# A change to a kernel

A Trainium2 kernel in raw Bass. Each change is traced through the code before it is run; then its result is given, and at the end why.

## The inputs

The reference program's inputs, by name, type and shape:

~~~text
L0_attn_a_x: float32 [8, 256, 128]
L0_attn_a_Wr: float32 [128, 128]
L0_attn_a_Wk: float32 [128, 128]
L0_attn_a_Wv: float32 [128, 128]
L0_attn_a_Wo: float32 [128, 128]
L0_attn_a_decay: float32 [128]
L0_attn_a_ln_w: float32 [128]
L0_attn_b_rotation_params: float32 [16, 8]
L0_attn_b_entangle_params: float32 [16, 8]
L0_ffn_gate_w: float32 [128, 8]
L0_ffn_gate_b: float32 [8]
L0_ffn_w1: float32 [8, 128, 256]
L0_ffn_b1: float32 [8, 256]
L0_ffn_w2: float32 [8, 256, 128]
L0_ffn_b2: float32 [8, 128]
L1_attn_a_time_decay: float32 [16, 1]
L1_attn_a_time_first: float32 [16, 1]
L1_attn_a_time_mix: float32 [1, 1, 128]
L1_attn_a_Wk: float32 [128, 128]
L1_attn_a_Wv: float32 [128, 128]
L1_attn_a_Wr: float32 [128, 128]
L1_attn_a_Wo: float32 [128, 128]
L1_attn_b_A_log: float32 [128, 16]
L1_attn_b_W_xdt: float32 [64, 128]
L1_attn_b_b_xdt: float32 [64]
L1_attn_b_W_dt: float32 [128, 64]
L1_attn_b_b_dt: float32 [128]
L1_attn_b_W_B: float32 [16, 128]
L1_attn_b_b_B: float32 [16]
L1_attn_b_W_C: float32 [16, 128]
L1_attn_b_b_C: float32 [16]
L1_attn_b_D: float32 [128]
L1_ffn_gamma: float32 [128]
L1_ffn_beta: float32 [128]
L1_ffn_w_q: float32 [2048, 128]
L1_ffn_keys: float32 [8, 32, 2, 128]
L1_ffn_key_in: float32 [1024, 128]
L1_ffn_key_out: float32 [1024, 128]
~~~

## The kernel

This version passes the check below. Parts that the changes do not touch are left out, as marked.

~~~python
import concourse.bass as bass
from concourse import mybir
from contextlib import ExitStack
F32 = mybir.dt.float32
F32R = mybir.dt.float32r
BF16 = mybir.dt.bfloat16
F16 = mybir.dt.float16
U32 = mybir.dt.uint32
ALU = mybir.AluOpType
ACT = mybir.ActivationFunctionType
AX = mybir.AxisListType
B, T, D = 8, 256, 128
N = B * T
NT = N // 128
CW = 512
NC = N // CW
BPC = CW // T
HEADS, HD = 16, 8
E, HID, TOPE = 8, 256, 2
HT = HID // 128
NS, DTR = 16, 64
PH, NK = 8, 32
TOPK = 8
NE = NK * NK
ET = NE // 128
LN_EPS, RMS_EPS, BN_EPS = 1e-5, 1e-6, 1e-5
W_STEP, W_ROWS = 32, 96
SPLITS = 7
(V_ROT, V_ENT, V_MIX, V_BDT, V_D, V_GAMMA, V_BETA, V_BXDT, V_BBC) = range(9)
def chunk(c, w=CW):
# ... lines 31 to 92 left out
def high_part(e, dst, src):
    return e.tensor_scalar(dst.bitcast(U32), src.bitcast(U32), CUT, CUT, ALU.logical_shift_right, ALU.logical_shift_left)
def product(e, out, w, x, start=True, stop=True):
    pairs = ((0, 0), (0, 1), (1, 0))
    for i, (a, b) in enumerate(pairs):
        mm = e.matmul(out, w[a], x[b], start=start and i == 0, stop=stop and i == len(pairs) - 1)
    return mm
class Kit:
    pass
def phase(nc, k):
    ctx = ExitStack()
    made = ctx.enter_context
    sems = []
    def clear():
        nc.clear_and_free_semaphores(sems)
        nc.all_engine_barrier()
    ctx.callback(clear)
    def sb(name, shape, dt=F32):
        return made(nc.sbuf_tensor(f"{name}_{k.stage}", shape, dt))
    def sem(name):
        sems.append(nc.alloc_semaphore(name=f"{name}_{k.stage}"))
        return sems[-1]
# ... lines 115 to 121 stand in the diff
    kr = t["L1_ffn_keys"].rearrange("(g h) n p c -> g (h n) p c", g=2)
    for g in range(2):
        e.dma_start(raw.keys[:, g, :, :], kr[g]).then_inc(raw.keys_loaded, 16)
    e.dma_start(raw.wq[:, :, :], t["L1_ffn_w_q"].rearrange("(s p) d -> p s d", p=128)).then_inc(raw.keys_loaded, 16)
    e.dma_start(k.key_out[:, :, :], t["L1_ffn_key_out"].rearrange("(s p) d -> p s d", p=128)).then_inc(raw.rest_loaded, 16)
    e.dma_start(k.gate_w[:, :], t["L0_ffn_gate_w"]).then_inc(raw.rest_loaded, 16)
    e.dma_start(k.gate_b[:, :], t["L0_ffn_gate_b"].rearrange("(n a) -> n a", a=1)).then_inc(raw.rest_loaded, 16)
    e.dma_start(k.A[:, :], t["L1_attn_b_A_log"]).then_inc(raw.rest_loaded, 16)
    def row(v, lo, n):
        return raw.small[v:v + 1, 0, lo:lo + n]
    for v, name in ((V_BDT, "L1_attn_b_b_dt"), (V_D, "L1_attn_b_D"), (V_GAMMA, "L1_ffn_gamma"), (V_BETA, "L1_ffn_beta")):
        e.dma_start(row(v, 0, D), t[name].rearrange("(a n) -> a n", a=1)).then_inc(raw.small_loaded, 16)
    for v, name in ((V_ROT, "L0_attn_b_rotation_params"), (V_ENT, "L0_attn_b_entangle_params")):
        e.dma_start(row(v, 0, D), t[name].rearrange("(o h) d -> o (h d)", o=1)).then_inc(raw.small_loaded, 16)
    e.dma_start(row(V_MIX, 0, D), t["L1_attn_a_time_mix"].rearrange("a b n -> (a b) n")).then_inc(raw.small_loaded, 16)
# ... lines 137 to 139 left out
    e.dma_start(raw.small[32:32 + E * HT, 0, :], t["L0_ffn_b1"].rearrange("e (s p) -> (e s) p", p=128)).then_inc(raw.small_loaded, 16)
# ... lines 141 to 143 left out
    e.dma_start(raw.small[NS:2 * NS, 3, :], t["L1_attn_b_W_C"]).then_inc(raw.small_loaded, 16)
    for r, name in ((32, "L1_attn_a_time_first"), (64, "L1_attn_a_time_decay")):
        e.dma_start(raw.by_head[r:r + 1, :], t[name].rearrange("h a -> a h")).then_inc(raw.small_loaded, 16)
    for s in range(0, W_ROWS, W_STEP):
        e.dma_start(k.b2[s:s + E, :], t["L0_ffn_b2"]).then_inc(raw.rest_loaded, 16)
class Raw:
    def __init__(self, sb, sem):
        self.w0, self.vec0 = sb("w0_nat", [128, 4, 128]), sb("vec_nat", [2, 128])
        self.w0_loaded = sem("w0_loaded")
        self.w = sb("w_nat", [128, 4, 128])
        self.key_in = sb("key_in_nat", [128, ET, D])
        self.keys = sb("keys_nat", [128, 2, 2, 128])
# ... lines 156 to 162 stand in the diff
def copy_groups(e, engine, k, groups, which, packed, done):
    for g in which:
        e.wait_ge(packed, g + 1)
        dst = groups[g]
        src = k.bank[g][:, :]
        if len(dst.shape) == 3:
            src = src.rearrange("p (a n) -> p a n", a=dst.shape[1])
        if engine == "scalar":
            e.activation(dst, src, ACT.Copy).then_inc(done, 1)
        else:
            e.tensor_copy(dst, src).then_inc(done, 1)
def setup(nc, k, t, raw):
    ctx, sb, sem = phase(nc, k)
    with ctx:
        xin = sb("xin", [128, NT, D])
# ... lines 178 to 181 left out
        with nc.Block() as block:
# ... lines 183 to 195 left out
            def _(e):
                e.memset(k.ident[:, :], 0.0).then_inc(filled, 1)
                e.memset(k.mean[:, :], 1.0 / D).then_inc(filled, 1)
# ... lines 199 to 208 left out
                e.tensor_tensor(k.centre[:, :], k.ident[:, :], k.mean[:, :], ALU.subtract).then_inc(const, 1)
# ... lines 210 to 214 left out
            def _(e):
                e.wait_ge(const, 1)
                for c in range(NC):
                    e.wait_ge(load_x[c], 16)
                    for j in range(4):
                        mm = e.transpose(k.bank[c][:, j * 128:(j + 1) * 128], xin[:, 4 * c + j, :], k.ident[:, :])
                    mm.then_inc(packed, 1)
# ... lines 222 to 224 left out
def prepare(nc, k, raw):
    ctx, sb, sem = phase(nc, k)
    with ctx:
# ... lines 228 to 235 left out
        with nc.Block() as block:
# ... lines 237 to 243 left out
            def _(e):
                e.wait_ge(raw.keys_loaded, 16 * 4)
                e.wait_ge(raw.w_loaded, 16 * 4)
                for g in range(len(groups)):
# ... lines 248 to 250 left out
                    for j in range(4):
                        mm = e.transpose(k.bank[g][:, j * 128:(j + 1) * 128], sources[g][j], k.ident[:, :])
                    mm.then_inc(packed, 1)
                e.wait_ge(copied, 1)
                for p in range(2):
                    for h in range(PH):
                        s = p * PH + h
                        mm = e.matmul(k.bank[7][:, s * NK:(s + 1) * NK], raw.wq[:, s, :],
                                      keysT[:, p, h * NK:(h + 1) * NK], start=True, stop=True)
                mm.then_inc(multiplied, 1)
            @block.scalar
            def _(e):
                copy_groups(e, "scalar", k, groups, range(1, len(groups), 2), packed, copied_act)
                e.wait_ge(multiplied, 1)
                e.activation(k.M[:, :], k.bank[7][:, :], ACT.Copy).then_inc(copied_act, 1)
# ... lines 266 to 275 left out
def store(nc, k, out):
    ctx, sb, sem = phase(nc, k)
    with ctx:
        xout = sb("xout", [128, NT, D])
        turned, copied, stored = sem("turned"), sem("copied"), sem("stored")
        outr = out.rearrange("b (s p) d -> p (b s) d", p=128)
        with nc.Block() as block:
            @block.tensor
            def _(e):
                for c in range(NC):
                    for j in range(4):
                        mm = e.transpose(k.bank[c][:, j * 128:(j + 1) * 128],
                                         k.xT[:, (4 * c + j) * 128:(4 * c + j + 1) * 128], k.ident[:, :])
                    mm.then_inc(turned, 1)
# ... lines 290 to 301 left out
def decay_attention(nc, k, t, raw):
    ctx, sb, sem = phase(nc, k)
    with ctx:
        ln = Norm(k, sem, "a0")
        dec = sb("dec", [128, 1])
        keep = sb("keep", [128, CW])
        scale = sb("scale", [128, T])
        first = sb("first", [128, T])
        clipm = sb("clipm", [128, CW])
        ksb, sr, y, ysq = sb("ksb", [128, N]), sb("sr", [128, N]), sb("y", [128, N]), sb("ysq", [128, N])
        kv = sb("kv", [128, 2, CW])
        kvm = sb("kvm", [128, 2, CW])
        state = sb("state", [128, 2, CW])
        rst2, yn = sb("rst2", [128, 2, CW]), sb("yn", [128, 2, CW])
# ... lines 316 to 322 stand in the diff
                e.wait_ge(w_cut, 1)
# ... lines 324 to 332 stand in the diff
            @block.tensor
            def _(e):
                ln.pe(e)
                e.wait_ge(raw.w0_loaded, 16 * 6)
                for j in range(4):
                    e.transpose(k.bank[7][:, j * 128:(j + 1) * 128], raw.w0[:, j, :], k.ident[:, :])
                e.transpose(k.bank[6][:, 0:2], raw.vec0[:, :], k.ident[0:2, 0:2]).then_inc(w_turned, 1)
                e.wait_ge(w_ready, 3)
                for c in range(NC):
                    e.wait_ge(ln.z_ready, c + 1)
                    if c >= 1:
                        e.wait_ge(r_ready, c)
# ... lines 345 to 361 left out
            def _(e):
                ln.act(e)
                e.wait_ge(w_ready, 1)
                e.activation(dec[:, :], k.vec0[:, 0:1], ACT.Sigmoid).then_inc(dec_ready, 1)
                for c in range(NC):
                    e.wait_ge(proj, 3 * c + 1)
                    e.activation(ksb[:, chunk(c)], k.bank[5][:, :], ACT.Copy).then_inc(k_ready, 1)
                    e.wait_ge(proj, 3 * c + 3)
                    e.activation(sr[:, chunk(c)], k.bank[4][:, :], ACT.Sigmoid).then_inc(r_ready, 1)
                for c in range(NC):
                    e.wait_ge(y_ready, c + 1)
                    e.activation(ysq[:, chunk(c)], y[:, chunk(c)], ACT.Square).then_inc(ysq_ready, 1)
                e.preload_act_table_set("natural_log_exp_and_others")
                for c in range(NC):
                    e.wait_ge(ms_ready, c + 1)
                    e.activation(k.logv[:, c % 2, :], k.bank[2 + c % 2][:, :], ACT.Ln,
                                 bias=k.eps_rms[:, 0:1]).then_inc(lg_ready, 1)
                    e.wait_ge(lg_ready, c + 1)
# ... lines 380 to 387 stand in the diff
                e.wait_ge(w_turned, 1)
                e.tensor_copy(k.vec0[:, :], k.bank[6][:, 0:2]).then_inc(w_ready, 1)
                e.tensor_copy(k.w0T[:, :, :], k.bank[7][:, :].rearrange("p (a n) -> p a n", a=4)).then_inc(w_ready, 1)
                e.wait_ge(w_ready, 2)
                e.tensor_scalar(k.w0T[:, 3, :], k.w0T[:, 3, :], k.vec0[:, 1:2], None, ALU.mult).then_inc(w_ready, 1)
                e.memset(first[:, :], 0.0).then_inc(prep, 1)
                e.wait_ge(prep, 1)
                e.memset(first[:, 0:1], 1.0).then_inc(prep, 1)
                e.wait_ge(dec_ready, 1)
                e.memset(keep[:, :], 1.0).then_inc(prep, 1)
                e.tensor_scalar(dec[:, :], dec[:, :], 1e-7, None, ALU.max).then_inc(prep, 1)
                e.wait_ge(prep, 4)
                e.tensor_scalar(keep[:, :], keep[:, :], dec[:, 0:1], None, ALU.mult).then_inc(prep, 1)
                e.wait_ge(prep, 5)
                e.tensor_tensor_scan(scale[:, :], keep[:, 0:T], first[:, :], 0.0, ALU.mult, ALU.add).then_inc(prep, 1)
                e.wait_ge(prep, 6)
                for b in range(BPC):
                    e.tensor_scalar(clipm[:, b * T:(b + 1) * T], scale[:, :], 1e10, 1.0, ALU.mult, ALU.min).then_inc(prep, 1)
                    e.memset(keep[:, b * T:b * T + 1], 0.0).then_inc(prep, 1)
                e.wait_ge(prep, 6 + 2 * BPC)
# ... lines 408 to 414 stand in the diff
                    e.tensor_tensor(kv[:, c % 2, :], k.bank[6][:, :], ksb[:, chunk(c)], ALU.mult).then_inc(kv_ready, 1)
                    e.wait_ge(kv_ready, c + 1)
                    e.tensor_tensor(kvm[:, c % 2, :], kv[:, c % 2, :], clipm[:, :], ALU.mult).then_inc(step, 1)
                    e.wait_ge(step, 2 * c + 1)
                    e.tensor_tensor_scan(state[:, c % 2, :], keep[:, :], kvm[:, c % 2, :], 0.0,
                                         ALU.mult, ALU.add).then_inc(step, 1)
                    e.wait_ge(step, 2 * c + 2)
                    e.wait_ge(r_ready, c + 1)
                    e.tensor_tensor(y[:, chunk(c)], state[:, c % 2, :], sr[:, chunk(c)], ALU.mult).then_inc(y_ready, 1)
                    if c == 0:
                        experts_apart()
# ... lines 426 to 435 left out
def mixture(nc, k):
    ctx, sb, sem = phase(nc, k)
    with ctx:
        ln = Norm(k, sem, "moe")
        top, shifted, ex = sb("top", [128, NT]), sb("shifted", [128, NT, E]), sb("ex", [128, NT, E])
        total, best = sb("total", [128, NT]), sb("best", [128, NT, 8])
        best_i, best_f = sb("best_i", [128, NT, 8], U32), sb("best_f", [128, NT, 8])
        picked, picked2 = sb("picked", [128, NT, E]), sb("picked2", [128, NT, E])
        wts = sb("wts", [128, NT, E])
        part16 = sb("part16", [128, 2, NT, E], BF16)
        part = sb("part", [128, NT, W_ROWS])
        partT, partT16 = sb("partT", [W_ROWS, N]), sb("partT16", [W_ROWS, N], BF16)
        pick = sb("pick", [W_ROWS, E, 128], BF16)
# ... lines 449 to 462 stand in the diff
        def wait(e, s, v):
            if not (isinstance(v, int) and v <= 0):
                e.wait_ge(s, v)
        def every_chunk(e, body):
            body(0)
            with e.Fori(1, NC - 1) as c:
                body(c)
            body(NC - 1)
        with nc.Block() as block:
            @block.gpsimd
            def _(e):
                e.memset(part[:, :, :], 0.0).then_inc(zeroed, 1)
                e.wait_ge(zeroed, 1)
                e.memset(pick[:, :, :], 0.0).then_inc(zeroed, 1)
                for s in range(3):
                    e.wait_ge(zeroed, s + 2)
                    e.affine_select(out=pick[:, :, :], in_=pick[:, :, :], compare_op=ALU.not_equal, fill=1.0,
                                    base=-W_STEP * s, pattern=[[-1, E], [0, 128]], channel_multiplier=1)\
                        .then_inc(zeroed, 1)
                e.wait_ge(zeroed, 5)
# ... lines 483 to 496 stand in the diff
                for c in range(NC):
                    e.wait_ge(ln.z_ready, c + 1)
                    if c >= 2:
                        e.wait_ge(gate_out, c - 1)
                    e.matmul(k.bank[GATE + c % 2][0:E, :], k.gate_w[:, :], k.zT[:, chunk(c)],
                             start=True, stop=True).then_inc(gate_mm, 1)
                def first(c, x):
# ... lines 504 to 510 stand in the diff
                        product(e, k.bank[j % 4][:, :], w, [a[:, bass.ds(c * CW, CW)] for a in (zh, zl)]).then_inc(hidden, 1)
                def spread(c, x):
                    wait(e, hw_ready, (c * E + x - 1) * HT)
                    e.matmul(k.bank[W0 + x % 2][:, :], pick[:, x, :], partT16[:, bass.ds(c * CW, CW)],
                             start=True, stop=True).then_inc(w_mm, 1)
                def second(c, x):
# ... lines 517 to 527 stand in the diff
                for t in range(NT):
                    mm = e.transpose(k.bank[W0][:, t * E:(t + 1) * E], gate[:, t * 128:(t + 1) * 128], k.ident[0:E, 0:E])
                mm.then_inc(logits, 1)
                for x in range(1, AHEAD):
                    first(0, x)
                e.wait_ge(split, SPLITS)
                for c in range(NC):
                    for q in range(4):
                        mm = e.transpose(k.bank[W0 + c][0:W_ROWS, q * 128:(q + 1) * 128], part[:, 4 * c + q, :], k.ident[:, :])
                    mm.then_inc(turned, 1)
                e.wait_ge(turned_act, NC)
                e.wait_ge(turned_dve, NC)
# ... lines 540 to 542 left out
                def body(c):
                    end = isinstance(c, int) and c == NC - 1
                    for x in range(E):
                        if not (end and x + AHEAD >= E):
                            first(c + (x + AHEAD) // E, (x + AHEAD) % E)
                        if not (end and x + 2 >= E):
                            spread(c + (x + 2) // E, (x + 2) % E)
                        second(c, x)
                every_chunk(e, body)
            @block.scalar
            def _(e):
                ln.act(e)
                def relu(c, x):
# ... lines 556 to 569 stand in the diff
                                 bias=k.gate_b[:, 0:1]).then_inc(gate_out, 1)
                relu(0, 0)
                e.wait_ge(g, 2)
                e.activation(ex[:, :, :], shifted[:, :, :], ACT.Exp).then_inc(ex_ready, 1)
                relu(0, 1)
                relu(0, 2)
                for c in range(NC):
                    e.wait_ge(turned, c + 1)
                    e.activation(partT16[:, chunk(c)], k.bank[W0 + c][0:W_ROWS, :], ACT.Copy).then_inc(turned_act, 1)
# ... lines 579 to 585 stand in the diff
            @block.vector
            def _(e):
                for c in range(NC):
                    ln.dve_chunk(e, c)
                    e.wait_ge(ln.z_ready, c + 1)
                    if c >= 2:
                        e.wait_ge(zl_ready, c - 1)
                    high_part(e, zcut[:, c % 2, :], k.zT[:, chunk(c)]).then_inc(zcut_ready, 1)
                    e.wait_ge(zcut_ready, c + 1)
                    e.tensor_copy(zh[:, chunk(c)], zcut[:, c % 2, :]).then_inc(zh_ready, 1)
                e.wait_ge(logits, 1)
                lg = k.bank[W0][:, 0:NT * E].rearrange("p (t x) -> p t x", x=E)
                e.tensor_reduce(top[:, :], lg, AX.X, ALU.max).then_inc(g, 1)
                e.wait_ge(g, 1)
                e.tensor_tensor(shifted[:, :, :], lg, along(top[:, :], E), ALU.subtract).then_inc(g, 1)
# ... lines 601 to 625 left out
                for s in range(3):
                    dst = part[:, :, s * W_STEP:s * W_STEP + E]
                    if s < 2:
# ... lines 629 to 631 left out
                        e.tensor_tensor(wts[:, :, :], wts[:, :, :], part16[:, s, :, :], ALU.subtract).then_inc(split, 1)
                        e.wait_ge(split, 3 * s + 3)
                    else:
                        e.tensor_copy(dst, wts[:, :, :]).then_inc(split, 1)
                for c in range(NC):
                    e.wait_ge(turned_act, c + 1)
                    e.tensor_copy(partT[:, chunk(c)], k.bank[W0 + c][0:W_ROWS, :]).then_inc(turned_dve, 1)
                def add(c):
                    e.wait_ge(expert_done, (c + 1) * E)
                    e.tensor_tensor(k.xT[:, bass.ds(c * CW, CW)], k.bank[SUM][:, :], k.xT[:, bass.ds(c * CW, CW)],
                                    ALU.add).then_inc(x_done, 1)
                def body(c):
                    for x in range(E):
                        wait(e, w_mm, c * E + x + 1)
                        for s in range(HT):
# ... lines 647 to 657 stand in the diff
                add(NC - 1)
Q_PARTS = (0, 0, 0, 1, 1, 2)
K_PARTS = (0, 1, 2, 0, 1, 0)
QK_ROWS = len(Q_PARTS) * HD
HC = HD + 1
HR = 8 * HC
MAX_ROWS = 3
def per_batch(e, step):
    step(0, 0)
    step(1, 1)
    with e.Fori(1, B // 2 - 1) as i:
        step(2 * i, 0)
# ... lines 670 to 672 left out
def head_attention(nc, k):
    ctx, sb, sem = phase(nc, k)
    with ctx:
        ln = Norm(k, sem, "hd")
        q = sb("q", [128, 2, CW])
        rest = sb("rest", [128, 2, CW])
        parts = sb("parts", [128, NC, 2, 3, CW], BF16)
# ... lines 680 to 688 left out
        recip, o = sb("recip", [128, 2 * HEADS]), sb("o", [128, 2, D])
# ... lines 690 to 701 left out
        def wait(e, s, v):
            if not (isinstance(v, int) and v <= 0):
                e.wait_ge(s, v)
        with nc.Block() as block:
            @block.sync
            def _(e):
# ... lines 708 to 737 left out
                def step(b, u):
                    ahead = not (isinstance(b, int) and b + 2 >= B)
# ... lines 740 to 742 left out
                    if not (isinstance(b, int) and b + 1 >= B):
# ... lines 744 to 749 left out
            def _(e):
# ... lines 751 to 753 left out
                for c in range(NC):
                    for w in range(2):
                        n = 2 * c + w
                        e.wait_ge(mid_ready, n + 1)
                        e.tensor_tensor(parts[:, c, w, 2, :], rest[:, n % 2, :], parts[:, c, w, 1, :],
                                        ALU.subtract).then_inc(lo_ready, 1)
# ... lines 760 to 770 left out
            def _(e):
                ln.act(e)
                def high(n):
# ... lines 774 to 776 left out
                    e.activation(parts[:, c, w, 0, :], src, ACT.Copy).then_inc(hi_ready, 1)
                high(0)
                for c in range(NC):
                    for w in range(2):
# ... lines 781 to 784 left out
                        e.activation(parts[:, c, w, 1, :], rest[:, n % 2, :], ACT.Copy).then_inc(mid_ready, 1)
                    e.wait_ge(v_turned, c + 1)
                    e.wait_ge(ones_set, 2)
                    e.activation(V[:, 4 * c:4 * c + 4, :, 0:HD].rearrange("p t h d -> p (t h) d"),
                                 k.bank[4 + c % 2].rearrange("p (a d) -> p a d", d=HD), ACT.Copy).then_inc(v_ready, 1)
                def both_out(b):
                    e.wait_ge(pv_group, (b + 1) * G2)
                    wait(e, both_turned, b)
                    e.activation(both[:, :, :], k.bank[6][0:HR, :].rearrange("p (g t) -> p g t", g=2),
                                 ACT.Copy).then_inc(both_ready, 1)
                def step(b, u):
                    for g in range(G2):
                        if g == 1 and not (isinstance(b, int) and b == 0):
# ... lines 798 to 806 left out
            def _(e):
                ln.pe(e)
                for c in range(NC):
# ... lines 810 to 812 left out
                    for j in range(4):
                        mm = e.transpose(k.bank[4 + c % 2][:, j * 128:(j + 1) * 128],
                                         k.zT[:, (4 * c + j) * 128:(4 * c + j + 1) * 128], k.ident[:, :])
                    mm.then_inc(v_turned, 1)
                e.wait_ge(v_ready, NC)
                def scores_for_max(b, u, g):
                    if g % (G1 // 2) == 0:
                        e.wait_ge(slot_loaded[u][g // (G1 // 2)], 16 * LOADS * (b // 2 + 1) if isinstance(b, int) else
# ... lines 821 to 823 left out
                    for a in range(2):
                        h = 2 * (g // 2) + a
                        mm = e.matmul(k.bank[g % 2][:, a * T:(a + 1) * T],
                                      slots[0:QK_ROWS, u, 0, h, tile * 128:(tile + 1) * 128],
                                      slots[0:QK_ROWS, u, 1, h, :], start=True, stop=True)
                    mm.then_inc(s1_ready, 1)
                def turn_max(b):
                    wait(e, max_ready, (b + 1) * G1)
                    wait(e, x_done, b - 1)
                    for s in range(2):
                        mm = e.transpose(k.bank[7][0:HEADS, s * 128:(s + 1) * 128], m[:, s, :], k.ident[:, :])
                    mm.then_inc(mt_ready, 1)
                def scores(b, u, g):
                    if g == 0:
                        e.wait_ge(max_loaded[u], 16 * MAX_ROWS * (b // 2 + 1) if isinstance(b, int) else 8 * MAX_ROWS * (b - u) + 16 * MAX_ROWS)
                    wait(e, p_ready, b * G2 + g - 1)
                    for a in range(2):
                        h = 2 * g + a
                        for j in range(2):
                            mm = e.matmul(k.psum[:, 2 + 2 * (g % 2) + a, j * T:(j + 1) * T],
                                          slots[0:QK_ROWS + MAX_ROWS, u, 1, h, j * 128:(j + 1) * 128],
                                          slots[0:QK_ROWS + MAX_ROWS, u, 0, h, :], start=True, stop=True)
                    mm.then_inc(s2_ready, 1)
                def values(b, u, g):
# ... lines 848 to 851 left out
                    for a in range(2):
                        h = 2 * g + a
                        for j in range(2):
                            mm = e.matmul(k.bank[6][0:HR, (h // 8) * T:(h // 8 + 1) * T],
# ... lines 856 to 858 left out
                    mm.then_inc(pv_group, 1)
                def turn_both(b):
                    wait(e, both_ready, b + 1)
                    wait(e, mstep, (b + 1) * 5 + 1 if not (isinstance(b, int) and b + 1 >= B) else B * 5)
                    wait(e, x_done, b)
                    for i in range(2):
                        for g in range(2):
                            mm = e.transpose(k.bank[7][:, (2 * i + g) * HR:(2 * i + g + 1) * HR],
                                             both[:, g, i * 128:(i + 1) * 128], k.ident[0:HR, 0:HR])
                    mm.then_inc(both_turned, 1)
                def turn_out(b):
                    wait(e, o_ready, b + 1)
                    for i in range(2):
                        mm = e.transpose(k.bank[7][:, i * 128:(i + 1) * 128], o[:, i, :], k.ident[:, :])
                    mm.then_inc(o_turned, 1)
# ... lines 874 to 876 left out
                def step(b, u):
                    ahead = not (isinstance(b, int) and b + 1 >= B)
                    for g in range(G2):
# ... lines 880 to 889 left out
                        if not (isinstance(b, int) and b == 0):
# ... lines 891 to 901 left out
            def _(e):
# ... lines 903 to 909 left out
                for c in range(NC):
                    if c + 1 < NC:
                        queries(c + 1)
                    for w in range(2):
# ... lines 914 to 919 left out
                        e.tensor_tensor(rest[:, n % 2, :], src, parts[:, c, w, 0, :], ALU.subtract).then_inc(rest_ready, 1)
                def maxima(b, u, between):
# ... lines 922 to 933 left out
                    if not (isinstance(b, int) and b < 2):
                        n = (b - u) if not isinstance(b, int) else b - u
# ... lines 936 to 938 left out
                    e.tensor_tensor(nrest[:, :], negm[:, :], mparts[:, u, 0, :], ALU.subtract).then_inc(mstep, 1)
# ... lines 940 to 942 left out
                    e.tensor_tensor(mparts[:, u, 2, :], nrest[:, :], mparts[:, u, 1, :], ALU.subtract).then_inc(mstep, 1)
# ... lines 944 to 958 left out
                def step(b, u):
                    if isinstance(b, int) and b == 0:
                        maxima(1, 1, lambda g: None)
                    elif isinstance(b, int) and b == B - 1:
# ... lines 963 to 969 left out
def time_mix_attention(nc, k):
    ctx, sb, sem = phase(nc, k)
    with ctx:
        ln = Norm(k, sem, "a1")
        mixed, xm = sb("mixed", [128, 2, CW]), sb("xm", [128, 2, CW])
        w = sb("w", [128, 1])
        now = sb("now", [128, 1])
        keep = sb("keep", [128, CW])
        kc, gate_r = sb("kc", [128, 2, CW]), sb("gate_r", [128, 2, CW])
        ek, kv = sb("ek", [128, 2, CW]), sb("kv", [128, 2, CW])
        en, floor = sb("en", [128, 2, CW]), sb("floor", [128, 1])
        past_k, past_kv = sb("past_k", [128, 2, CW]), sb("past_kv", [128, 2, CW])
        num, den = sb("num", [128, 2, CW]), sb("den", [128, 2, CW])
        xm_ready, mix_ready, proj, kc_ready, ek_ready, gate_ready = sem("xm_ready"), sem("mix_ready"), sem("proj"), sem("kc_ready"), sem("ek_ready"), sem("gate_ready")
        w1_ready, w_ready, prep, step, kv_ready, y_ready, o_ready, x_done = sem("w1_ready"), sem("w_ready"), sem("prep"), sem("step"), sem("kv_ready"), sem("y_ready"), sem("o_ready"), sem("x_done")
# ... lines 985 to 989 left out
        with nc.Block() as block:
# ... lines 991 to 1024 left out
            def _(e):
# ... lines 1026 to 1029 left out
                e.activation(w[:, :], w[:, :], ACT.Exp, scale=-1.0).then_inc(w_ready, 1)
                e.wait_ge(floor_set, 1)
                def mixed_in(c):
# ... lines 1033 to 1035 left out
                    e.activation(mixed[:, c % 2, :], k.zT[:, chunk(c)], ACT.Copy, scale=k.vec(V_MIX)).then_inc(mixed_ready, 1)
# ... lines 1037 to 1063 left out
            def _(e):
                ln.dve(e)
                e.wait_ge(w_ready, 1)
# ... lines 1067 to 1116 left out
def state_space(nc, k):
    ctx, sb, sem = phase(nc, k)
    with ctx:
        ln = Norm(k, sem, "ss")
        one = sb("one", [128, 1])
        xdt = sb("xdt", [DTR, 2, CW])
        v, neg = sb("v", [128, 2, CW]), sb("neg", [128, 2, CW])
        dt, dtu = sb("dt", [128, N]), sb("dtu", [128, N])
        bc, bc_rest, bc_mid = sb("bc", [2 * NS, 2, CW]), sb("bc_rest", [2 * NS, 2, CW]), sb("bc_mid", [2 * NS, 2, CW], BF16)
# ... lines 1126 to 1128 left out
        Bs, Ab, Bu = sb("Bs", [128, NC, CW]), sb("Ab", [128, NC, CW]), sb("Bu", [128, NC, CW])
        h, hc, a_now = sb("h", [128, NC, CW]), sb("hc", [128, NC, CW]), sb("a_now", [128, 2])
# ... lines 1131 to 1137 left out
        def wait(e, s, v):
            if not (isinstance(v, int) and v <= 0):
                e.wait_ge(s, v)
# ... lines 1141 to 1148 left out
        with nc.Block() as block:
            @block.gpsimd
            def _(e):
# ... lines 1152 to 1159 left out
                for c in range(NC):
                    u = c % 2
                    e.wait_ge(mid_ready, c + 1)
                    e.tensor_tensor(parts[4 * NS:6 * NS, chunk(c)], bc_rest[:, u, :], bc_mid[:, u, :], ALU.subtract).then_inc(parts_ready, 1)
# ... lines 1164 to 1172 left out
            def _(e):
# ... lines 1174 to 1203 left out
                def state(n, s):
                    end = isinstance(n, int) and n == NS - 1
                    for c in range(NC):
# ... lines 1207 to 1211 left out
                        e.matmul(k.bank[4 + c][:, :], k.ident[:, :], hc[:, c, :], start=isinstance(n, int) and n == 0,
# ... lines 1213 to 1220 left out
            def _(e):
# ... lines 1222 to 1224 left out
                def rows_in(c):
# ... lines 1226 to 1235 left out
                    e.activation(parts[0:2 * NS, chunk(c)], bc[:, u, :], ACT.Copy).then_inc(hi_ready, 1)
                def softplus(c):
# ... lines 1238 to 1242 left out
                    e.activation(bc_mid[:, u, :], bc_rest[:, u, :], ACT.Copy).then_inc(mid_ready, 1)
# ... lines 1244 to 1254 left out
                def state(n, s):
                    wait(e, a_now_ready, n + 1)
                    for c in range(NC):
# ... lines 1258 to 1260 left out
                        e.activation(Bs[:, c, :], k.bank[c % 2][:, :], ACT.Copy).then_inc(bs_ready, 1)
# ... lines 1262 to 1265 left out
            def _(e):
# ... lines 1267 to 1271 left out
                def steps_in(c):
# ... lines 1273 to 1276 left out
                    e.tensor_tensor(bc_rest[:, u, :], bc[:, u, :], parts[0:2 * NS, chunk(c)], ALU.subtract).then_inc(rest_ready, 1)
# ... lines 1278 to 1299 left out
                def state(n, s):
                    if not (isinstance(n, int) and n == NS - 1):
# ... lines 1302 to 1325 left out
PW = 256
# ... lines 1327 to 1333 left out
HI = NE // 128
def product_keys(nc, k):
    ctx, sb, sem = phase(nc, k)
    with ctx:
# ... lines 1338 to 1357 left out
        G, WG = sb("G", [128, ET, PW]), sb("WG", [128, ET, PW])
# ... lines 1359 to 1368 left out
        def wait(e, s, v):
            if not (isinstance(v, int) and v <= 0):
                e.wait_ge(s, v)
        def last(p, n=1):
            return isinstance(p, int) and p + n >= PAIRS
        def sim_use(p):
            return 2 * p if isinstance(p, int) and p < 2 else 6 * p - 8
        def gelu_use(p):
            return 6 * p + 6 - (4 if last(p) else 2 if last(p, 2) else 0)
        def loop(e, body):
            body(0)
            with e.Fori(1, PAIRS - 2) as p:
                body(p)
            body(PAIRS - 2)
            body(PAIRS - 1)
        with nc.Block() as block:
            @block.tensor
            def _(e):
# ... lines 1387 to 1394 left out
                def activations(p):
                    for t in range(4):
                        wait(e, a_used, gelu_use(p) + t - 1)
                        for j in range(2):
                            mm = e.matmul(k.bank[A0 + t % 2][:, j * PW:(j + 1) * PW],
                                          k.key_inT[:, (2 * t + j) * 128:(2 * t + j + 1) * 128],
                                          k.zT[:, bass.ds(p * PW, PW)], start=True, stop=True)
                        mm.then_inc(a_mm, 1)
                def turn(p):
# ... lines 1404 to 1407 left out
                    for i, src in enumerate((split[:, 0, :], split[:, 1, :], share[:, :, :].rearrange("p a b -> p (a b)"))):
                        mm = e.transpose(k.bank[TB][:, i * 128:(i + 1) * 128], src, k.ident[:, :])
                    mm.then_inc(turned, 1)
                def outer(p, a):
                    wait(e, oh_ready, 2 * p + a + 1)
                    wait(e, rows_ready, 2 * p + 2)
                    for q in range(2):
                        done = QUARTERS * p + 2 * a + q
                        wait(e, joined, done - 1)
                        for i in range(QW):
                            n = q * QW + i
                            at = q * QW + i
                            mm = e.matmul(k.psum[:, O0 + at // 16, (at % 16) * 4 * HI:(at % 16 + 1) * 4 * HI], onehot[:, a, :, n],
                                          rows[:, :, :, :, a * OW + n], start=True, stop=True)
                        mm.then_inc(outer_mm, 1)
                def out(p):
                    wait(e, wg_ready, 2 * p + 2)
                    wait(e, x_done, p)
                    for j in range(ET):
                        mm = e.matmul(k.bank[XB][:, 0:PW], k.key_out[:, j, :], WG[:, j, :], start=(j == 0), stop=(j == ET - 1))
                    mm.then_inc(out_mm, 1)
# ... lines 1429 to 1432 left out
                def body(p):
                    if not last(p, 2):
                        sim(p + 2)
                    activations(p)
                    outer(p, 0)
                    outer(p, 1)
                    if not last(p):
                        turn(p + 1)
                    out(p)
                loop(e, body)
            @block.scalar
            def _(e):
# ... lines 1445 to 1450 left out
                def sims_out(p):
                    wait(e, topi_ready, p)
                    for t in range(2):
                        wait(e, a_mm, sim_use(p) + t + 1)
                        e.activation(sims[:, t, :], k.bank[A0 + t][:, :], ACT.Copy).then_inc(a_used, 1)
# ... lines 1456 to 1461 left out
                def numbers(p):
                    wait(e, topi_ready, p + 1)
                    wait(e, cand_key_ready, p)
                    e.activation(topf[:, 0, :, :], topi[:, 0, :, :], ACT.Copy, scale=float(NK)).then_inc(topf_ready, 1)
                    e.activation(topf[:, 1, :, :], topi[:, 1, :, :], ACT.Copy).then_inc(topf_ready, 1)
                def positions(p):
                    wait(e, pos_ready, p + 1)
                    wait(e, hit_ready, p)
                    e.activation(posf[:, :, :].rearrange("p b a -> p a b"), pos[:, :, :], ACT.Copy).then_inc(posf_ready, 1)
# ... lines 1471 to 1474 left out
                def parts_out(p):
                    wait(e, split_i_ready, p + 1)
                    wait(e, turned, p)
                    e.activation(split[:, :, :], split_i[:, :, :], ACT.Copy).then_inc(split_ready, 1)
# ... lines 1479 to 1481 left out
                    e.activation(shareT[:, 0, :], k.bank[TB][:, 256:384], ACT.Copy).then_inc(turned_out_part, 1)
                    e.activation(highT[:, :], k.bank[TB][:, 128:256], ACT.Copy).then_inc(turned_out_part, 1)
                    e.activation(lowT[:, :], k.bank[TB][:, 0:128], ACT.Copy).then_inc(turned_out, 1)
                def highs_out(p, a):
                    for q in range(2):
# ... lines 1487 to 1489 left out
                        e.activation(high_part_of[:, q, :, :, :],
                                     k.psum[:, O0 + 2 * q:O0 + 2 * q + 2, :].rearrange("p b (n s t j) -> p s t j (b n)", s=2, t=2, j=HI)[:, 0],
                                     ACT.Copy).then_inc(high_out, 1)
                sims_out(0)
                e.activation(low_no[:, :, :], along(k.iota_f[:, :], OW), ACT.Copy).then_inc(low_made, 1)
# ... lines 1495 to 1501 left out
                def body(p):
                    if not last(p, 2):
                        sims_out(p + 2)
                    gelus(p)
                    highs_out(p, 0)
                    if not last(p):
                        exponentials(p + 1)
                    highs_out(p, 1)
                    if not last(p):
                        parts_out(p + 1)
                    if not last(p, 2):
                        numbers(p + 2)
                        positions(p + 2)
                loop(e, body)
            @block.gpsimd
            def _(e):
# ... lines 1518 to 1545 left out
                def body(p):
                    if not last(p, 2):
                        sums(p + 2)
                        keys(p + 2)
                loop(e, body)
            @block.vector
            def _(e):
# ... lines 1553 to 1566 left out
                def normalise(p):
                    wait(e, a_mm, sim_use(p - 1) + 2 if not (isinstance(p, int) and p == 0) else 0)
# ... lines 1569 to 1590 left out
                def top_sums(p):
# ... lines 1592 to 1603 left out
                    e.tensor_tensor(shifted[:, :, :], best[:, :, :], best[:, :, 0:1].broadcast_to([128, 2 * PH, 8]),
                                    ALU.subtract).then_inc(shifted_ready, 1)
# ... lines 1606 to 1636 left out
                def low_part(p):
                    wait(e, turned_out, p + 1)
                    wait(e, rows_ready, 2 * p)
                    e.tensor_tensor(shareT[:, 1, :], k.bank[TB][:, 256:384], shareT[:, 0, :], ALU.subtract).then_inc(low_share, 1)
# ... lines 1641 to 1688 left out
                def body(p):
                    if not last(p, 2):
                        normalise(p + 2)
                    low_part(p)
                    share_rows(p)
                    one_hot(p, 0)
                    if not (isinstance(p, int) and p == 0):
                        add(p - 1)
                    one_hot(p, 1)
                    if not last(p):
                        pick(p + 1)
                    join(p, 0)
                    if not last(p):
                        experts(p + 1)
                    weigh(p, 0)
                    if not last(p, 2):
                        top_keys(p + 2)
                    join(p, 1)
                    weigh(p, 1)
                    if not last(p, 2):
                        top_numbers(p + 2)
                        top_sums(p + 2)
                loop(e, body)
                add(PAIRS - 1)
def build(nc, t, out, stages):
    ctx = ExitStack()
    with ctx:
        def sb(name, shape, dt=F32):
            return ctx.enter_context(nc.sbuf_tensor(name, shape, dt))
        k = Kit()
        k.psum = ctx.enter_context(nc.psum_tensor("psum", [128, 8, CW], F32))
        k.bank = [k.psum[:, i, :] for i in range(8)]
        k.xT, k.zT = sb("xT", [128, N]), sb("zT", [128, N])
        k.ident, k.mean, k.centre = sb("ident", [128, 128]), sb("mean", [128, 128]), sb("centre", [128, 128])
        k.iota_i, k.iota_f = sb("iota_i", [128, 128], mybir.dt.int32), sb("iota_f", [128, 128])
        k.eps_ln, k.eps_rms = sb("eps_ln", [128, 1]), sb("eps_rms", [128, 1])
        k.w0T, k.w1T = sb("w0T", [128, 4, 128]), sb("w1T", [128, 4, 128])
        k.vec0 = sb("vec0", [128, 2])
# ... lines 1727 to 1733 stand in the diff
        k.vec = lambda v: k.smallT[:, 0, v:v + 1]
        k.b1 = k.smallT[:, 0, 32:32 + E * HT]
        k.w_xdtT, k.w_dtT, k.w_bcT = k.smallT[:, 1, 0:DTR], k.smallT[0:DTR, 2, :], k.smallT[:, 3, 0:2 * NS]
        k.stage = 0
        raw_ctx, raw_sb, raw_sem = phase(nc, k)
        with raw_ctx:
            raw = Raw(raw_sb, raw_sem)
            setup(nc, k, t, raw)
            k.stage = 1
            decay_attention(nc, k, t, raw)
            k.stage = 2
            prepare(nc, k, raw)
# ... lines 1746 to 1751 left out
_INS = ['L0_attn_a_x', 'L0_attn_a_Wr', 'L0_attn_a_Wk', 'L0_attn_a_Wv', 'L0_attn_a_Wo', 'L0_attn_a_decay',
        'L0_attn_a_ln_w', 'L0_attn_b_rotation_params', 'L0_attn_b_entangle_params', 'L0_ffn_gate_w',
        'L0_ffn_gate_b', 'L0_ffn_w1', 'L0_ffn_b1', 'L0_ffn_w2', 'L0_ffn_b2', 'L1_attn_a_time_decay',
# ... lines 1755 to 1758 left out
def kernel(**inputs):
# ... lines 1760 to 1769 left out
    out = nc.dram_tensor("out_0_dram", (B, T, D), _mybir.dt.float32, kind="ExternalOutput").ap()
# ... lines 1771 to 1773 left out
~~~

## The check

Each version is built for the chip and then run in the instruction-level simulator with its race detector on. The run must end, and the outputs must be finite and agree with the reference within bounds. A version can fail by a data race, a semaphore race, a deadlock, NaN or inf, wrong values, a read of memory that it has not written, or a refusal by the build. The simulator fills memory that was never written with NaN and refuses most reads of bytes that still belong to an earlier tile. The race detector takes semaphore waits and drains, with what follows from them, as order. Queue order serves between TensorE's matmuls and transposes, except in the row-tile case below; on another engine it does not order a compute instruction's write after an earlier compute instruction's read, whatever the distance. It also counts as data races, when nothing orders them, two engines on one PSUM bank and 32-partition quadrant, reads included; two matmuls from different row tiles of one tiling mode into one bank and quadrant; and two Pool instructions in which different Q7 cores both read or both write the same 16 partitions, the cores being counted from each operand's start partition. A wait on an engine's compute instruction covers its earlier compute instructions. Most reads of SBUF or PSUM bytes last written under another tensor's name are refused, padding included.

## Change 1, to the kernel above

~~~diff
--- before.py
+++ after.py
@@ -115,7 +115,8 @@
     return ctx, sb, sem
 def load_the_rest(e, t, k, raw):
     e.dma_start(raw.w1[:, :, :], t["L0_ffn_w1"].rearrange("e c h -> c e h")).then_inc(raw.experts_loaded, 16)
-    e.dma_start(raw.w2[:, :, :], t["L0_ffn_w2"].rearrange("e (s p) c -> p (e s) c", p=128)).then_inc(raw.experts_loaded, 16)
+    e.dma_start(k.w2[:, :, :, :].rearrange("p e s c -> p (e s) c"),
+                t["L0_ffn_w2"].rearrange("e (s p) c -> p (e s) c", p=128)).then_inc(raw.experts_loaded, 16)
     for j, name in enumerate(("L1_attn_a_Wk", "L1_attn_a_Wv", "L1_attn_a_Wr", "L1_attn_a_Wo")):
         e.dma_start(raw.w[:, j, :], t[name]).then_inc(raw.w_loaded, 16)
     e.dma_start(raw.key_in[:, :, :], t["L1_ffn_key_in"].rearrange("(s p) d -> p s d", p=128)).then_inc(raw.keys_loaded, 16)
@@ -156,7 +157,6 @@
         self.wq = sb("wq_nat", [128, 2 * PH, D])
         self.small = sb("small_nat", [128, 4, 128])
         self.w1, self.w1cut = sb("w1", [128, E, HID]), sb("w1cut", [128, E, HID])
-        self.w2, self.w2cut = sb("w2", [128, E * HT, D]), sb("w2cut", [128, E * HT, D])
         self.by_head = sb("by_head", [128, HEADS])
         self.w_loaded, self.keys_loaded, self.small_loaded = sem("w_loaded"), sem("keys_loaded"), sem("small_loaded")
         self.experts_loaded, self.rest_loaded = sem("experts_loaded"), sem("rest_loaded")
@@ -316,7 +316,7 @@
         dec_ready, prep, proj, k_ready, r_ready = sem("dec_ready"), sem("prep"), sem("proj"), sem("k_ready"), sem("r_ready")
         kv_ready, step, y_ready, ysq_ready, ms_ready = sem("kv_ready"), sem("step"), sem("y_ready"), sem("ysq_ready"), sem("ms_ready")
         lg_ready, rs_ready, yn_ready, o_ready, x_done = sem("lg_ready"), sem("rs_ready"), sem("yn_ready"), sem("o_ready"), sem("x_done")
-        w_cut, w_split, w2_high, w_turned, w_ready = sem("w_cut"), sem("w_split"), sem("w2_high"), sem("w_turned"), sem("w_ready")
+        w_cut, w_split, w_turned, w_ready = sem("w_cut"), sem("w_split"), sem("w_turned"), sem("w_ready")
         with nc.Block() as block:
             @block.gpsimd
             def _(e):
@@ -324,9 +324,6 @@
                 e.tensor_copy(k.w1h[:, :, :], raw.w1cut[:, :, :]).then_inc(w_split, 1)
                 e.wait_ge(w_split, 1)
                 e.tensor_tensor(k.w1l[:, :, :], raw.w1[:, :, :], raw.w1cut[:, :, :], ALU.subtract).then_inc(w_split, 1)
-                e.wait_ge(w_cut, 2)
-                e.tensor_tensor(k.w2l[:, :, :, :].rearrange("p e s c -> p (e s) c"), raw.w2[:, :, :], raw.w2cut[:, :, :],
-                                ALU.subtract).then_inc(w_split, 1)
             @block.sync
             def _(e):
                 load_the_rest(e, t, k, raw)
@@ -380,8 +377,6 @@
                     if c >= 2:
                         e.wait_ge(yn_ready, c - 1)
                     e.activation(rst2[:, c % 2, :], k.logv[:, c % 2, :], ACT.Exp, scale=-0.5).then_inc(rs_ready, 1)
-                e.wait_ge(w_cut, 2)
-                e.activation(k.w2h[:, :, :, :].rearrange("p e s c -> p (e s) c"), raw.w2cut[:, :, :], ACT.Copy).then_inc(w2_high, 1)
             @block.vector
             def _(e):
                 ln.dve(e)
@@ -408,7 +403,6 @@
                 def experts_apart():
                     e.wait_ge(raw.experts_loaded, 16 * 2)
                     high_part(e, raw.w1cut[:, :, :], raw.w1[:, :, :]).then_inc(w_cut, 1)
-                    high_part(e, raw.w2cut[:, :, :], raw.w2[:, :, :]).then_inc(w_cut, 1)
                 for c in range(NC):
                     e.wait_ge(proj, 3 * c + 2)
                     e.wait_ge(k_ready, c + 1)
@@ -449,14 +443,12 @@
         gate = sb("gate", [E, N])
         gate_mm, gate_out = sem("gate_mm"), sem("gate_out")
         zcut, zh, zl = sb("zcut", [128, 2, CW]), sb("zh", [128, N], F32R), sb("zl", [128, N], F32R)
-        h, hcut = sb("h", [128, 4, HT, CW]), sb("hcut", [128, 4, HT, CW])
-        hh, hl = sb("hh", [128, 4, HT, CW], F32R), sb("hl", [128, 4, HT, CW], F32R)
+        h = sb("h", [128, 4, HT, CW])
         zeroed, logits, g, ex_ready, split = sem("zeroed"), sem("logits"), sem("gate_step"), sem("ex_ready"), sem("split")
         turned, turned_act, turned_dve = sem("turned"), sem("turned_act"), sem("turned_dve")
         hidden, h_ready, w_mm, hw_ready = sem("hidden"), sem("h_ready"), sem("w_mm"), sem("hw_ready")
         expert_done, x_done = sem("expert_done"), sem("x_done")
-        zcut_ready, hh_ready = sem("zcut_ready"), sem("hh_ready")
-        zh_ready, zl_ready, high_ready, low_ready = sem("zh_ready"), sem("zl_ready"), sem("high_ready"), sem("low_ready")
+        zcut_ready, zh_ready, zl_ready = sem("zcut_ready"), sem("zh_ready"), sem("zl_ready")
         JT = E * HT
         AHEAD = 3
         W0, GATE, SUM = 4, 6, 6
@@ -483,14 +475,6 @@
                 for c in range(NC):
                     e.wait_ge(zcut_ready, c + 1)
                     e.tensor_tensor(zl[:, chunk(c)], k.zT[:, chunk(c)], zcut[:, c % 2, :], ALU.subtract).then_inc(zl_ready, 1)
-                def body(c):
-                    for x in range(E):
-                        for s in range(HT):
-                            wait(e, high_ready, c * JT + x * HT + s + 1)
-                            wait(e, expert_done, c * E + (x - 3))
-                            e.tensor_tensor(hl[:, x % 4, s, :], h[:, x % 4, s, :], hcut[:, x % 4, s, :],
-                                            ALU.subtract).then_inc(low_ready, 1)
-                every_chunk(e, body)
             @block.tensor
             def _(e):
                 ln.pe(e)
@@ -504,7 +488,7 @@
                     for s in range(HT):
                         j = x * HT + s
                         wait(e, h_ready, c * JT + (j - 3))
-                        if isinstance(c, int) and s == 0:
+                        if x == 0 and s == 0:
                             e.wait_ge(zh_ready, c + 1)
                             e.wait_ge(zl_ready, c + 1)
                         w = [a[:, x, s * 128:(s + 1) * 128] for a in (k.w1h, k.w1l)]
@@ -517,11 +501,10 @@
                     if x == 0:
                         wait(e, x_done, c)
                         e.matmul(k.bank[SUM][:, :], k.b2[:, :], partT[:, bass.ds(c * CW, CW)], start=True, stop=False)
+                    wait(e, hw_ready, (c * E + x + 1) * HT)
                     for s in range(HT):
-                        wait(e, hh_ready, c * JT + x * HT + s + 1)
-                        wait(e, low_ready, c * JT + x * HT + s + 1)
-                        mm = product(e, k.bank[SUM][:, :], [a[:, x, s, :] for a in (k.w2h, k.w2l)],
-                                     [a[:, x % 4, s, :] for a in (hh, hl)], start=False, stop=(x == E - 1 and s == HT - 1))
+                        mm = e.matmul(k.bank[SUM][:, :], k.w2[:, x, s, :], h[:, x % 4, s, :], start=False,
+                                      stop=(x == E - 1 and s == HT - 1))
                     mm.then_inc(expert_done, 1)
                 first(0, 0)
                 e.wait_ge(gate_out, NC)
@@ -556,14 +539,9 @@
                     for s in range(HT):
                         j = x * HT + s
                         wait(e, hidden, c * JT + j + 1)
-                        wait(e, low_ready, (c * E + x - 3) * HT)
+                        wait(e, expert_done, c * E + x - 3)
                         e.activation(h[:, x % 4, s, :], k.bank[j % 4][:, :], ACT.Relu,
                                      bias=k.b1[:, j:j + 1]).then_inc(h_ready, 1)
-                def round_high(c, x):
-                    for s in range(HT):
-                        wait(e, high_ready, c * JT + x * HT + s + 1)
-                        wait(e, expert_done, c * E + (x - 3))
-                        e.activation(hh[:, x % 4, s, :], hcut[:, x % 4, s, :], ACT.Copy).then_inc(hh_ready, 1)
                 for c in range(NC):
                     e.wait_ge(gate_mm, c + 1)
                     e.activation(gate[:, chunk(c)], k.bank[GATE + c % 2][0:E, :], ACT.Identity,
@@ -579,7 +557,6 @@
                 def body(c):
                     end = isinstance(c, int) and c == NC - 1
                     for x in range(E):
-                        round_high(c, x)
                         if not (end and x + AHEAD >= E):
                             relu(c + (x + AHEAD) // E, (x + AHEAD) % E)
                 every_chunk(e, body)
@@ -647,11 +624,6 @@
                             wait(e, h_ready, c * JT + x * HT + s + 1)
                             e.tensor_tensor(h[:, x % 4, s, :], k.bank[W0 + x % 2][:, :], h[:, x % 4, s, :],
                                             ALU.mult).then_inc(hw_ready, 1)
-                        for s in range(HT):
-                            wait(e, hh_ready, (c * E + x - 3) * HT)
-                            wait(e, low_ready, (c * E + x - 3) * HT)
-                            wait(e, hw_ready, c * JT + x * HT + s + 1)
-                            high_part(e, hcut[:, x % 4, s, :], h[:, x % 4, s, :]).then_inc(high_ready, 1)
                         if x == 0 and not (isinstance(c, int) and c == 0):
                             add(c - 1)
                 every_chunk(e, body)
@@ -1727,7 +1699,7 @@
         k.smallT = sb("smallT", [128, 4, 128])
         k.key_inT, k.key_out, k.M = sb("key_inT", [128, NE]), sb("key_out", [128, ET, D]), sb("M", [128, 2 * PH * NK])
         k.w1h, k.w1l = sb("w1h", [128, E, HID], F32R), sb("w1l", [128, E, HID], F32R)
-        k.w2h, k.w2l = sb("w2h", [128, E, HT, D], F32R), sb("w2l", [128, E, HT, D], F32R)
+        k.w2 = sb("w2", [128, E, HT, D])
         k.gate_w, k.gate_b, k.b2 = sb("gate_w", [128, E]), sb("gate_b", [E, 1]), sb("b2", [W_ROWS, D])
         k.A, k.qscale, k.one_minus_mix = sb("A", [128, NS]), sb("qscale", [128, 1]), sb("one_minus_mix", [128, 1])
         k.sq, k.logv, k.rstd = sb("sq", [128, 2, CW]), sb("logv", [128, 2, CW]), sb("rstd", [128, 2, CW])
~~~

### Trace

1. Hunks in order.
   - `load_the_rest`: the w2 DMA target moves from `raw.w2` to `k.w2`, with the same `experts_loaded` +16.
   - `Raw`: `w2` and `w2cut` are dropped.
   - Decay: semaphore `w2_high` goes. So do the Pool w2 subtract, the ACT copy to `w2h` and the DVE `high_part` on w2.
   - Mixture buffers: `hcut, hh, hl` go, along with `hh_ready, high_ready, low_ready`.
   - Mixture Pool: the `hl` loop goes.
   - `first`: the zh/zl wait is now under `x == 0 and s == 0`.
   - `second`: waits `hw_ready`; one fp32 matmul per s into bank 6.
   - `relu`: waits `expert_done` instead of `low_ready`; `round_high` goes.
   - Mixture DVE: the `high_part` loop goes.
   - `build`: `w2h, w2l` become `k.w2` [128, 8, 2, 128] fp32.

2. Who writes `k.w2` before its first read? The DMA in `load_the_rest` writes `k.w2[:, :, :, :].rearrange("p e s c -> p (e s) c")`, 128 partitions × 16 × 128. The source `(s p) c -> p (e s) c` has the same shape. Partitions stay on dim 0, and e and s merge contiguously. The tensor is allocated in `build` before stage 0 and lives throughout, so no other tensor holds those bytes.

3. Is that DMA ordered before PE's read in `mixture`? `experts_apart` on DVE runs `e.wait_ge(raw.experts_loaded, 16 * 2)`, the full count of both transfers (w1 and w2). The removed DVE instruction stood after that wait, and the wait itself stays. The phase then ends with `nc.all_engine_barrier()`, and `mixture` is a later phase. The Trainium skill's DMA page says the full increment means all data landed; DVE holds it and the barrier passes it to PE.

4. Decay counts. `w_cut` now ends at 1. The printed waiter on Pool is `e.wait_ge(w_cut, 1)`, and both waits for 2 are removed with their blocks. `w_split` ends at 2; its printed wait is for 1. `w2_high` had only its increment among printed lines. Lines 426 to 435 are left out and are not guessed at. The DVE neighbours of the removed `high_part` are the w1 cut and the next chunk's `proj` wait; neither touched w2.

5. `first`: are any zh/zl chunks read unwaited?
   - First trips: `first(0, 0)` waits zh and zl for 1; `first(0, 1..7)` follow it on PE.
   - `body(0)` at x=5 calls `first(1, 0)`, with waits for 2.
   - Fori c=1 calls `first(c + 1, 0)`, waits c+2 = 3. Fori c=2 waits 4.
   - `body(3)` calls only `first(3, 3..7)`, after that wait for 4.
   
   So each chunk has its wait before its first product. Both semaphores reach NC = 4: DVE makes four `zh_ready`, Pool four `zl_ready`. Runtime values in waits already occur, for example `wait(e, h_ready, c * JT + (j - 3))`.

6. `second`: does `(c * E + x + 1) * HT` match? DVE increments `hw_ready` twice per expert. For (0,0) the wait is 2; for (1,3) it is 24, with 8+4 = 12 experts done; for (3,7) it is 64 = 4·8·2. Each therefore covers both s slices of its own expert, and the wait stands before both matmuls.

7. Operands. lhsT `k.w2[:, x, s, :]` is [hidden 128, d 128] and rhs `h[:, x % 4, s, :]` is [hidden 128, 512], both plain F32 in SBUF. The output is 512 fp32, one bank. The x == 0 matmul `k.b2` × `partT`, also F32 with 512 columns, opens the group with `start=True, stop=False`. The new ones use `start=False` and add into bank 6 in PE order. No narrowing is involved: the product is w2·h in full instead of three split terms, so the value does not get less exact.

8. Could `relu` overwrite h while something still reads it? `relu(c, x)` writes slot x%4, last used by expert number cE+x-4. Its new wait `expert_done, c * E + x - 3` demands that this expert's matmuls have ended.
   - relu(0,3) waits 0, skipped; slot 3 is fresh.
   - relu(0,4) waits 1: second(0,0) done, slot 0.
   - relu(1,0) waits 5: expert 4, slot 0.
   - relu(3,7) waits 28: the expert with index 27, which is (3,3), slot 3.
   
   DVE's in-place multiply of the old contents is covered too, since `second` waited on its `hw_ready`. Pool no longer reads h, so losing `low_ready` frees nothing still in use.

9. DVE's multiply against older users of the slot: it waits `h_ready, c * JT + x * HT + s + 1`, which follows relu, which follows `expert_done`. The bank W0+x%2 that it reads is refilled by `spread` only after `hw_ready, (c * E + x - 1) * HT`, that is, expert x-2 multiplied. Removal of `high_part` leaves the two multiplies and `add` side by side; they touch separate bytes: h slices s=0 and s=1, and xT.

10. Does a cycle arise? PE body at (0,0): `first(0,3)` j=6 waits h_ready 3, provided by relu(0,0) and relu(0,1), which ACT issues before the body. `spread(0,2)` waits hw_ready 2, expert 0's multiplies; they need expert 0's spread, in lines left out (540 to 542). `second(0,0)` then raises expert_done to 1, releasing relu(0,4). PE's next `first(0,4)` j=8 waits h_ready 5: relu(0,2), which has no expert_done wait. j=9 waits 6, also relu(0,2).
    At a middle trip, `first` for expert n+3 needs relu n+1, which needs expert_done n-2, and PE has issued seconds through n-1. Relu n+3 needs expert_done n, also issued before. No cycle.

11. Chunk edge: `second(1, 0)` waits `x_done` 1. DVE reaches `add(0)` after the two multiplies of (1,0). Those need relu(1,0) (expert_done 5) and spread(1,0) (hw_ready 14, experts up to 6); `add(0)` needs expert_done 8, and `second(0,7)` precedes `second(1,0)` on PE. `spread(1,1)`, issued just before `second(0,7)`, waits hw_ready 16, expert 7 multiplied, which DVE does before (1,0). That closes. The last chunk ends with `add(NC - 1)` waiting 32.

12. Bank 6 between DVE's add and PE: the x == 0 `wait(e, x_done, c)` precedes the b2 matmul. The earlier uses as gate and turned bank are closed by `e.wait_ge(gate_out, NC)`, `e.wait_ge(turned_act, NC)` and `e.wait_ge(turned_dve, NC)`. Space only falls: `w2h` and `w2l` took 16 KiB per partition and `k.w2` takes 8; the h splits and raw pair go as well.

13. Weighing: every removed wait has a successor or went with the instruction it guarded, and no printed fault remains. The riskiest access is ACT's relu write into the h slot that PE now reads directly; `wait(e, expert_done, c * E + x - 3)` closes it. The forecast is a pass, with the left-out lines as residual risk.

Verdict before the run: it passes the check (chance of passing: 90 in 100).

### Result

The version passed the check. It also gave the right result on a Trainium2 chip.

## Why change 1 passed

A near version failed with a data race:

~~~text
RaceCondition: Single-core race (core 0)
READ(zl_3) without proper synchronization with prior op WRITE(zl_3) which is Pool instruction #27, but this READ is only synchronized with Pool instructions through #26.
Prior Instruction I-588 :  PL TensorTensor wait:S[zcut_ready_3]>=3 out=[dt.float32r@zl_3_set+1024:[[2048, 128], [1, 512]]] in=[dt.float32@zT_set+1024:[[2048, 128], [1, 512]], dt.float32@zcut_3_set:[[1024, 128], [1, 512]]] op=AluOpType.subtract  update:S[zl_ready_3]++1
[cut]
~~~

From that version to this one:

~~~diff
--- before.py
+++ after.py
@@ -489,5 +489,5 @@
                         j = x * HT + s
                         wait(e, h_ready, c * JT + (j - 3))
-                        if isinstance(c, int) and s == 0:
+                        if x == 0 and s == 0:
                             e.wait_ge(zh_ready, c + 1)
                             e.wait_ge(zl_ready, c + 1)
~~~

The change removes Pool's `hl` loop and, with it, `wait(e, low_ready, c * JT + x * HT + s + 1)` in `second`. In the earlier kernel Pool ran its four `zl` subtracts before that loop. Any `low_ready` wait on TensorE therefore also covered all of `zl`, by the check's rule that a wait on an engine's compute instruction covers its earlier compute instructions. The condition `isinstance(c, int) and s == 0`, false for a loop register, was harmless there.

With `low_ready` gone, only `zl_ready` orders Pool's `zl` writes before `first`. The near version keeps the old condition. In the Fori trips `first(c + 1, 0)` then waits for nothing on `zl`. The message fits: the write waits for `zcut_ready` 3 and lands at offset 1024, which is chunk 2, and the read is synchronized only through Pool #26, likely chunk 1's subtract from the wait in `body(0)`.

`if x == 0 and s == 0:` also waits under a register `c`: 3 in trip 1 and 4 in trip 2. The message names `zl` alone; `zh` is likely still covered by the `hw_ready` waits, since DVE writes `zh` before its multiplies.

The trace in hindsight. The forecast was right. Step 5 decided it: it ran `first` over both Fori trips and found waits for 3 and 4, which is what the near version lacks. Step 8 considered the loss of `low_ready` only for `h`, and no step says that those waits had also covered `zl`; step 13 accordingly names the relu write as riskiest, though step 5 had already closed the real place. Recounted and holding: `hw_ready` 2, 24 and 64; `expert_done` 1, 5 and 28; the final `add` at 32. Step 4 leaves lines 426 to 435 open and step 10 leaves 540 to 542 open; the pass settles both for the simulator, and the chip's right result agrees.

To carry over. When an edit removes an engine's later work and the waits on it, list every earlier write of that engine which those waits also covered. Then check that each such write is still covered by a wait that stands before the read, in the same trip or earlier, also in the trips where the loop index is a register, where an `isinstance(c, int)` guard skips the wait under it.
